# A change to a kernel

A Trainium2 kernel in Tile. Each change is traced through the code before it is run; then its result is given, and at the end why.

## The inputs

The reference program's inputs, by name, type and shape:

~~~text
L0_attn_hidden_states: float32 [16, 256, 128]
L0_attn_Wq: float32 [128, 128]
L0_attn_bq: float32 [128]
L0_attn_Wk: float32 [128, 128]
L0_attn_bk: float32 [128]
L0_attn_Wv: float32 [128, 128]
L0_attn_bv: float32 [128]
L0_attn_Wfq: float32 [128, 128]
L0_attn_bfq: float32 [128]
L0_attn_Wfk: float32 [128, 128]
L0_attn_bfk: float32 [128]
L0_ffn_norm_scale: float32 [128]
L0_ffn_gate_w: float32 [32, 128]
L0_ffn_gate_b: float32 [32]
L0_ffn_w1: float32 [32, 256, 128]
L0_ffn_b1: float32 [32, 256]
L0_ffn_w2: float32 [32, 128, 128]
L0_ffn_b2: float32 [32, 128]
~~~

## The kernel

This version passes the check below.

~~~python
import math
from collections import deque
from contextlib import ExitStack
import concourse.bass as bass
import concourse.tile as tile
from concourse import mybir
from concourse.masks import make_identity
from concourse._compat import with_exitstack
F32 = mybir.dt.float32
BF16 = mybir.dt.bfloat16
U32 = mybir.dt.uint32
I32 = mybir.dt.int32
AF = mybir.ActivationFunctionType
ALU = mybir.AluOpType
AX = mybir.AxisListType
PE = mybir.EngineType.PE
POOL = mybir.EngineType.Pool
PSUM = bass.MemoryType.PSUM
DRAM = bass.MemoryType.DRAM
P = 128
NJ = 4
TB = NJ * P
SEQ = 2
GB = 4
GJ = GB * NJ
NE = 32
TOPK = 4
NH = 16
HD = 8
KVW = P + NH
EW = 3 * P
RB = 5
assert P * TOPK + NE * (RB - 1) == P * RB
BW = RB * P
BT = 25
RT = BT * RB
NT = (GJ * P + NE * (BT - 1)) // BT
NT = -(-NT // NJ) * NJ
NQ = NT // NJ
NB = NT * BT
LIMIT = 7.0
ALPHA = 1.702
EPS = 1e-5
SILU_LIMIT = ALPHA * LIMIT / (1.0 + math.exp(-ALPHA * LIMIT))
NONE = -1.0e38
ROUND = 8388608.0
@with_exitstack
def kernel_body(
    ctx: ExitStack,
    tc: tile.TileContext,
    x: bass.AP,
    wq: bass.AP,
    wk: bass.AP,
    wv: bass.AP,
    wfq: bass.AP,
    wfk: bass.AP,
    bq: bass.AP,
    bk: bass.AP,
    bv: bass.AP,
    bfq: bass.AP,
    bfk: bass.AP,
    norm_scale: bass.AP,
    gate_w: bass.AP,
    gate_b: bass.AP,
    w1: bass.AP,
    b1: bass.AP,
    w2: bass.AP,
    b2: bass.AP,
    out: bass.AP,
):
    nc = tc.nc
    n_tok = x.shape[0]
    n_blk = n_tok // TB
    n_grp = n_blk // GB
    x_blk = x.rearrange("(b i p s) h -> b p i (s h)", i=SEQ, p=P, s=2)
    out_blk = out.rearrange("(b i p s) h -> b p i (s h)", i=SEQ, p=P, s=2)
    const = ctx.enter_context(tc.tile_pool(name="const", bufs=1))
    wpool = ctx.enter_context(tc.tile_pool(name="weights", bufs=1))
    grp = ctx.enter_context(tc.tile_pool(name="grp", bufs=2))
    tmp = ctx.enter_context(tc.tile_pool(name="tmp", bufs=2))
    small = ctx.enter_context(tc.tile_pool(name="small", bufs=2))
    ep = ctx.enter_context(tc.tile_pool(name="ep", bufs=2))
    dram = ctx.enter_context(tc.tile_pool(name="dram", bufs=1, space=DRAM))
    ps_h = ctx.enter_context(tc.tile_pool(name="ps_h", bufs=2, space=PSUM))
    ps_t = ctx.enter_context(tc.tile_pool(name="ps_t", bufs=2, space=PSUM))
    ps_o = ctx.enter_context(tc.tile_pool(name="ps_o", bufs=1, space=PSUM))
    ps_bg = ctx.enter_context(tc.tile_pool(name="ps_bg", bufs=3, space=PSUM))
    x_tiles = {}
    def load_x(b):
        xt = tmp.tile([P, NJ, P], F32, tag="rows", name=f"x_{b}", bufs=8)
        nc.sync.dma_start(xt.rearrange("p (i s) h -> p i (s h)", i=SEQ), x_blk[b])
        x_tiles[b] = xt
    for b in range(GB):
        load_x(b)
    def column(ap, name):
        t = const.tile([P, 1], F32, tag=name, name=name)
        nc.sync.dma_start(t, ap.rearrange("(p o) -> p o", o=1))
        return t
    def spread(ap, name, place=None):
        t = place
        if t is None:
            t = const.tile([P, ap.shape[0]], F32, tag=name, name=name)
        nc.sync.dma_start(t, ap.partition_broadcast(P))
        return t
    def square(ap, name, place=None):
        t = place
        if t is None:
            t = wpool.tile([P, P], F32, tag=name, name=name)
        nc.sync.dma_start(t, ap)
        return t
    ns_c = column(norm_scale, "ns_c")
    gate_sb = wpool.tile([P, NE], F32, tag="gate_sb", name="gate_sb")
    nc.sync.dma_start(gate_sb, gate_w)
    gb_s = spread(gate_b, "gb_s")
    b1_sb = tmp.tile([P, NE, 2], F32, tag="b1_sb", name="b1_sb", bufs=1)
    nc.sync.dma_start(b1_sb, b1)
    ident = const.tile([P, P], F32, tag="ident", name="ident")
    make_identity(nc, ident)
    def select(t, pattern, base, step):
        nc.gpsimd.affine_select(
            out=t, in_=t, compare_op=ALU.is_ge, fill=0.0,
            base=base, pattern=pattern, channel_multiplier=step,
        )
    upto_self = const.tile([P, 2, P], BF16, tag="upto_self", name="upto_self")
    nc.gpsimd.memset(upto_self, 1.0)
    select(upto_self[:, 0, :], [[1, P]], 0, -1)
    nc.vector.tensor_copy(upto_self[:, 1, :], ident)
    zero = tmp.tile([P, NJ * P], F32, tag="x1", name="zero", bufs=3)
    nc.gpsimd.memset(zero, 0.0)
    xs = [dram.tile([NB + GJ * P, BW], F32, tag=f"xs_{g}", name=f"xs_{g}") for g in range(n_grp)]
    ys = [dram.tile([NB, BW], F32, tag=f"ys_{g}", name=f"ys_{g}") for g in range(n_grp)]
    FILLS = NT // NJ // 2
    def cleared(g, pieces):
        part = NB * BW // P // (NT // NJ)
        rows = xs[g][0:NB, :].rearrange("n w -> (n w)").rearrange(
            "(p i c w) -> p i c w", p=P, i=FILLS, w=part
        )
        for i in pieces:
            nc.sync.dma_start(
                rows[:, i], zero[:, 0:part].unsqueeze(1).to_broadcast([P, 2, part])
            )
    w_sb = wpool.tile([P, NE, EW], F32, tag="w_sb", name="w_sb")
    for c in range(NE // 8):
        s = slice(c * 8, (c + 1) * 8)
        nc.sync.dma_start(w_sb[:, s, 0 : 2 * P], w1[:, s].rearrange("h e t f -> h e (t f)"))
    cleared(0, range(FILLS))
    for c in range(NE // 8):
        s = slice(c * 8, (c + 1) * 8)
        nc.sync.dma_start(w_sb[:, s, 2 * P : EW], w2[:, s])
    w_flat = w_sb.rearrange("p e c -> p (e c)")
    b2_sb = wpool.tile([P, P], F32, tag="b2_sb", name="b2_sb")
    for t in range(NJ):
        nc.sync.dma_start(b2_sb[t * NE : (t + 1) * NE, :], b2)
    banks = deque([(ps_bg, "bg")])
    def bank(name):
        pool, tag = banks[0]
        banks.rotate(-1)
        return pool.tile([P, TB], F32, tag=tag, name=name)
    wq_sb, wk_sb, wv_sb = square(wq, "wq_sb"), square(wk, "wk_sb"), square(wv, "wv_sb")
    fold_a, fold_b = (
        tmp.tile([P, RB, P], F32, tag="gt", name=f"fold_{i}", bufs=4) for i in range(2)
    )
    wfq_sb = square(wfq, "wfq_sb", fold_a[:, 0, :])
    wfk_sb = square(wfk, "wfk_sb", fold_a[:, 1, :])
    bq_c, bk_c = column(bq, "bq_c"), column(bk, "bk_c")
    bv_s = spread(bv, "bv_s", fold_a[:, 2, :])
    bfq_s = spread(bfq, "bfq_s", fold_a[:, 3, :])
    bfk_s = spread(bfk, "bfk_s", fold_a[:, 4, :])
    def transposed(src, name, pool=None, tag="bg"):
        width = src.shape[2]
        pt = (pool or ps_bg).tile([P, TB], F32, tag=tag, name=name)
        for j in range(NJ):
            nc.tensor.transpose(pt[:width, j * P : (j + 1) * P], src[:, j, :], ident)
        return pt
    less = fold_b[:, 0, :]
    nc.vector.tensor_scalar(less, ident, -1.0 / P, ns_c, ALU.add, ALU.mult)
    even = fold_b[:, 1, :]
    nc.gpsimd.memset(even, -1.0 / P)
    def folded(w, bias, chosen, name):
        width = bias.shape[1]
        pw = ps_h.tile([P, TB], F32, tag="ph", name=f"pw_{name}")[:, 0:width]
        nc.tensor.matmul(pw, less, w, start=True, stop=False)
        nc.tensor.matmul(pw, chosen, bias, start=False, stop=True)
        if len(w.shape) > 2:
            pw = pw.rearrange("p (e c) -> p e c", e=w.shape[1])
        nc.scalar.copy(w, pw)
    nc.vector.tensor_scalar(gb_s, gb_s, 1.0 / P, None, ALU.mult)
    folded(gate_sb, gb_s, ident, "gate")
    def fold_experts():
        for c in range(NE // 2):
            folded(
                w_sb[:, 2 * c : 2 * c + 2, 0 : 2 * P], b1_w.rearrange("p r f -> p (r f)"),
                pairs[c // (NE // 4)][:, c % (NE // 4), :], f"w{c}",
            )
        nc.vector.tensor_scalar(b2_sb, b2_sb, ALPHA, None, ALU.mult)
    def fold_attention():
        for w_a, b_a, w_b, b_b, name in (
            (wk_sb, bk_c, wfk_sb, bfk_s, "k"), (wq_sb, bq_c, wfq_sb, bfq_s, "q"),
        ):
            pw = ps_h.tile([P, TB], F32, tag="ph", name=f"pwa_{name}")
            nc.tensor.transpose(pw[:, 0:P], w_a, ident)
            c = small.tile([P, 1], F32, tag="wc", name=f"wc_{name}")
            nc.vector.tensor_reduce(c, pw[:, 0:P], AX.X, ALU.add)
            nc.vector.tensor_scalar(c, c, b_a, 1.0 / P, ALU.subtract, ALU.mult)
            wT = tmp.tile([P, P], F32, tag="wb", name=f"wT_{name}", bufs=1)
            nc.vector.tensor_scalar(wT, pw[:, 0:P], c, None, ALU.subtract)
            nc.tensor.matmul(pw[:, P : 2 * P], wT, w_b, start=True, stop=True)
            nc.vector.scalar_tensor_tensor(
                w_a, b_b, 1.0 / P, pw[:, P : 2 * P], ALU.mult, ALU.add
            )
        pw = ps_h.tile([P, TB], F32, tag="ph", name="pwa_v")
        nc.tensor.matmul(
            pw[:, 0:P], even, wv_sb, start=True, stop=True
        )
        wv_b = tmp.tile([P, P], F32, tag="wb", name="wv_b", bufs=1)
        nc.vector.scalar_tensor_tensor(wv_b, bv_s, 1.0 / P, pw[:, 0:P], ALU.mult, ALU.add)
        nc.vector.tensor_tensor(wv_sb, wv_sb, wv_b, ALU.add)
    def moments(srcs, name):
        n = len(srcs) * NJ
        bufs = 2 if len(srcs) == 1 else 1
        stats = small.tile(
            [P, n, nc.vector.BN_STATS_DIM], F32, tag=f"stats{n}", name=f"st_{name}", bufs=bufs
        )
        mv = small.tile(
            [P, n, nc.vector.BN_AGGR_DIM], F32, tag=f"mv{n}", name=f"mv_{name}", bufs=bufs
        )
        for j in range(n):
            nc.vector.bn_stats(stats[:, j, :], srcs[j // NJ][:, j % NJ, :])
            nc.vector.bn_aggr(mv[:, j, :], stats[:, j, :])
        return mv
    def coefficients(srcs, name):
        mv = moments(srcs, name)
        mean, var = mv[:, :, 0], mv[:, :, 1]
        n = len(srcs) * NJ
        bufs = 2 if len(srcs) == 1 else 1
        def new(tag, k):
            return small.tile([P, k, n], F32, tag=f"{tag}{n}", name=f"{tag}_{name}", bufs=bufs)
        rr, sq, ra, co = new("rr", 2), new("sq", 2), new("ra", 1)[:, 0, :], new("co", 4)
        nc.vector.tensor_scalar(rr[:, 0, :], var, EPS, None, ALU.add)
        nc.vector.reciprocal(ra, rr[:, 0, :])
        nc.vector.tensor_tensor(ra, ra, var, ALU.mult)
        nc.vector.tensor_scalar(rr[:, 1, :], ra, EPS, None, ALU.add)
        nc.scalar.activation(sq, rr, AF.Sqrt)
        nc.vector.reciprocal(rr, sq)
        nc.vector.tensor_tensor(co[:, 0, :], rr[:, 0, :], rr[:, 1, :], ALU.mult)
        nc.vector.tensor_tensor(co[:, 1, :], co[:, 0, :], mean, ALU.mult)
        nc.vector.tensor_scalar(co[:, 1, :], co[:, 1, :], -1.0, 1.0, ALU.mult, ALU.add)
        nc.vector.tensor_scalar(co[:, 2, :], rr[:, 0, :], 0.5, 1.0, ALU.mult, ALU.add)
        nc.vector.scalar_tensor_tensor(
            co[:, 3, :], rr[:, 0, :], -0.5, mean, ALU.mult, ALU.mult
        )
        return co
    class Block:
        pass
    class Group:
        def __init__(self, g, name):
            self.g, self.name = g, name
            self.blocks = []
            self.n = grp.tile([P, GB], BF16, tag="n", name=f"n_{name}", bufs=3)
            self.row = grp.tile([P, 2, GJ], U32, tag="row", name=f"row_{name}", bufs=3)
        def held(self, b, tag, shape, dtype, bufs):
            t = grp.tile(shape, dtype, tag=tag, name=f"{tag}_{self.name}{b}", bufs=bufs)
            setattr(self.blocks[b], tag, t)
        def enter(self, b):
            self.blocks.append(Block())
            self.held(b, "tn", [P, NJ, P], F32, GB + 1)
            self.blocks[b].xr = dram.tile(
                [P, NJ * P], F32, tag=f"xr_{self.name}{b}", name=f"xr_{self.name}{b}"
            )
            self.held(b, "rank", [P, P], BF16, 2 * GB + 2)
            self.held(b, "combT", [P, P], F32, 2 * GB + 2)
            return self.blocks[b]
        def sort(self, b):
            self.held(b, "seg", [P, P], F32, 2 * GB + 2)
            self.held(b, "seg_b", [P, P], BF16, 2 * GB + 2)
            self.held(b, "off", [P, P], BF16, 2 * GB + 2)
            return self.blocks[b]
    def split(src, dtype, engine, tag, name, bufs=1):
        dst = tmp.tile([P, NJ, P], dtype, tag=tag, name=f"{tag}_{name}", bufs=bufs)
        if engine is nc.scalar:
            for t in range(NJ):
                engine.mul(dst[:, t, :], src, own[:, t : t + 1])
        else:
            engine.tensor_tensor(
                dst, src.unsqueeze(1).to_broadcast([P, NJ, P]),
                own.unsqueeze(2).to_broadcast([P, NJ, P]), ALU.mult,
            )
        return dst
    def route(st, src, b, co):
        name = f"{st.name}{b}"
        k = st.enter(b)
        tn = k.tn
        for j in range(NJ):
            nc.vector.tensor_scalar(
                tn[:, j, :], src[:, j, :], co[:, 0, j : j + 1], co[:, 1, j : j + 1],
                ALU.mult, ALU.add,
            )
        yield
        pt = transposed(tn, f"pt_{name}")
        tT = tmp.tile([P, TB], F32, tag="cols", name=f"tT_{name}", bufs=6)
        nc.scalar.copy(tT, pt)
        xr = tmp.tile([P, NJ, P], F32, tag="xr", name=f"xr_{name}", bufs=3)
        for j in range(NJ):
            nc.scalar.activation(
                xr[:, j, :], src[:, j, :], AF.Identity, scale=co[:, 2, j : j + 1],
                bias=co[:, 3, j : j + 1],
            )
        nc.scalar.dma_start(k.xr, xr.rearrange("p j h -> p (j h)"))
        yield
        pgate = bank(f"pgate_{name}").rearrange("p (j e) -> p j e", j=NJ)
        for j in range(NJ):
            nc.tensor.matmul(
                pgate[:, j, 0:NE], tT[:, j * P : (j + 1) * P], gate_sb, start=True, stop=True
            )
        g = small.tile([P, NJ, NE + TOPK], F32, tag="gates", name=f"gates_{name}")
        nc.gpsimd.memset(g[:, :, NE:], NONE)
        nc.scalar.copy(g[:, :, 0:NE], pgate[:, :, 0:NE])
        yield
        v8 = small.tile([P, NJ, 8], F32, tag="v8", name=f"v8_{name}")
        left = small.tile([P, NJ, NE + TOPK], F32, tag="left", name=f"left_{name}")
        for j in range(NJ):
            nc.vector.max(v8[:, j, :], g[:, j, 0:NE])
        nc.vector.memset(v8[:, :, TOPK:], NONE)
        for j in range(NJ):
            nc.vector.match_replace(left[:, j, :], v8[:, j, :], g[:, j, :], 2.0 * NONE)
        m = small.tile([P, NJ, NE], BF16, tag="m", name=f"m_{name}")
        nc.vector.tensor_tensor(m, left[:, :, 0:NE], g[:, :, 0:NE], ALU.not_equal)
        comb = small.tile([P, NJ, NE], F32, tag="comb", name=f"comb_{name}")
        nc.vector.tensor_tensor(
            comb, g[:, :, 0:NE], v8[:, :, 0:1].to_broadcast([P, NJ, NE]), ALU.subtract
        )
        nc.scalar.activation(comb, comb, AF.Exp)
        yield
        prank = bank(f"prank_{name}")
        nc.tensor.matmul(
            prank[:, 0 : 2 * P], m.rearrange("p j e -> p (j e)"),
            upto_self.rearrange("p c t -> p (c t)"), start=True, stop=True,
        )
        n = small.tile([P, 1], F32, tag="n32", name=f"n32_{name}")
        nc.vector.tensor_scalar(
            n, prank[:, P - 1 : P], 1.0 / RB, (RB - 1) / (2.0 * RB), ALU.mult, ALU.add
        )
        nc.vector.tensor_scalar(st.n[:, b : b + 1], n, ROUND, ROUND, ALU.add, ALU.subtract)
        mT = small.tile([P, P], BF16, tag="mT", name=f"mT_{name}")
        nc.scalar.copy(mT, prank[:, P : 2 * P])
        nc.vector.tensor_tensor(k.rank, prank[:, 0:P], mT, ALU.mult)
        nc.vector.tensor_tensor(comb, comb, m, ALU.mult)
        ws = small.tile([P, NJ], F32, tag="ws", name=f"ws_{name}")
        nc.vector.tensor_reduce(ws, comb, AX.X, ALU.add)
        nc.vector.reciprocal(ws, ws)
        nc.vector.tensor_scalar(ws, ws, 0.5 / ALPHA, None, ALU.mult)
        nc.vector.tensor_tensor(
            comb, comb, ws.unsqueeze(2).to_broadcast([P, NJ, NE]), ALU.mult
        )
        yield
        pc = bank(f"pc_{name}")
        nc.tensor.transpose(pc[:, 0:P], comb.rearrange("p j e -> p (j e)"), ident)
        nc.scalar.copy(k.combT, pc[:, 0:P])
        yield
    scattered = {}
    def dispatch(st):
        name, n = st.name, st.n
        nx = small.tile([P, GB + 1], BF16, tag="nx", name=f"nx_{name}")
        nc.vector.memset(nx[:, 0:1], 0.0)
        with nc.allow_low_precision("whole numbers up to 128"):
            for b in range(GB):
                nc.vector.tensor_tensor(
                    nx[:, b + 1 : b + 2], nx[:, b : b + 1], n[:, b : b + 1], ALU.add
                )
        pq = bank(f"pq_{name}")
        nc.tensor.matmul(pq[:, 0:GB], tri, n, start=True, stop=True)
        nc.tensor.matmul(pq[:, 8 : 8 + GB], same, nx[:, 0:GB], start=True, stop=False)
        nc.tensor.matmul(pq[:, 8 : 8 + GB], late, n, start=False, stop=True)
        nc.tensor.matmul(pq[:, 16:18], same, nx[:, GB - 1 : GB + 1], start=True, stop=True)
        lo = small.tile([P, GB], F32, tag="lo", name=f"lo_{name}")
        hi = small.tile([P, GB], F32, tag="hi", name=f"hi_{name}")
        at = small.tile([P, GB], F32, tag="at", name=f"at_{name}")
        nc.vector.tensor_copy(lo, pq[:, 0:GB])
        nc.vector.tensor_tensor(hi, lo, n, ALU.add)
        nc.vector.tensor_tensor(at, pq[:, 8 : 8 + GB], lo, ALU.subtract)
        nt = small.tile([P, 2], F32, tag="nt", name=f"nt_{name}")
        nc.vector.tensor_scalar(
            nt, pq[:, 16:18], 1.0 / BT, (BT - 1) / (2.0 * BT), ALU.mult, ALU.add
        )
        nt_b = small.tile([P, 2], BF16, tag="nt_b", name=f"nt_b_{name}")
        with nc.allow_low_precision("whole numbers up to 32"):
            nc.vector.tensor_scalar(nt_b, nt, ROUND, ROUND, ALU.add, ALU.subtract)
        pf = bank(f"pf_{name}")
        for c in range(2):
            nc.tensor.matmul(
                pf[:, 2 * c : 2 * c + 2], first_exp[:, c, :], nt_b, start=True, stop=True
            )
        f = small.tile([P, 4], F32, tag="f", name=f"f_{name}")
        nc.vector.tensor_copy(f, pf[:, 0:4])
        nc.vector.scalar_tensor_tensor(
            at, f[:, 1:2].to_broadcast([P, GB]), float(BT), at, ALU.mult, ALU.add
        )
        pick = small.tile([P, GB, 2 * NJ], F32, tag="pick", name=f"pick_{name}")
        nc.vector.tensor_copy(pick[:, :, NJ:], own.unsqueeze(1).to_broadcast([P, GB, NJ]))
        nc.vector.tensor_tensor(
            pick[:, :, 0:NJ], at.unsqueeze(2).to_broadcast([P, GB, NJ]),
            own.unsqueeze(1).to_broadcast([P, GB, NJ]), ALU.mult,
        )
        yield
        past = small.tile([NE, NT], BF16, tag="past", name=f"past_{name}")
        nc.vector.tensor_scalar(past, iota_f[:NE, 0:NT], f[:NE, 3:4], None, ALU.is_ge)
        pex = bank(f"pex_{name}")
        nc.tensor.matmul(pex[:, 0:NT], ones[:NE, :], past, start=True, stop=True)
        st.at_w = small.tile([P, NT], I32, tag="at_w", name=f"at_w_{name}")
        ex = small.tile([P, NT], F32, tag="ex", name=f"ex_{name}")
        nc.vector.tensor_scalar(ex, pex[:, 0:NT], float(NE - 1), None, ALU.min)
        nc.vector.tensor_scalar(st.at_w, ex, float(EW), None, ALU.mult)
        yield
        sc = []
        for b in range(GB):
            js = slice(b * NJ, (b + 1) * NJ)
            k = st.sort(b)
            seg = k.seg
            nc.vector.tensor_scalar(seg, iota_f, lo[:, b : b + 1], None, ALU.is_ge)
            nc.vector.scalar_tensor_tensor(
                seg, iota_f, hi[:, b : b + 1], seg, ALU.is_lt, ALU.mult
            )
            nc.vector.scalar_tensor_tensor(
                k.off, iota_f, lo[:, b : b + 1], seg, ALU.subtract, ALU.mult
            )
            nc.scalar.copy(k.seg_b, seg)
            pi = bank(f"pi_{name}{b}")
            nc.tensor.matmul(pi[:, 0 : 2 * NJ], seg, pick[:, b, :], start=True, stop=True)
            num = small.tile([P, 2, NJ], F32, tag="num", name=f"num_{name}{b}")
            nc.vector.tensor_scalar(num[:, 0, :], pi[:, 0:NJ], self_f, None, ALU.add)
            nc.vector.scalar_tensor_tensor(
                num[:, 1, :], pi[:, NJ : 2 * NJ], 0.0, spare[:, js], ALU.is_equal, ALU.mult
            )
            nc.vector.tensor_tensor(num[:, 1, :], num[:, 1, :], num[:, 0, :], ALU.add)
            nc.vector.tensor_copy(st.row[:, :, js], num)
            yield
            rank4 = split(k.rank, BF16, nc.vector, "rank4", f"{name}{b}")
            pa = bank(f"pa_{name}{b}").rearrange("p (j c) -> p j c", j=NJ)
            for t in range(NJ):
                nc.tensor.matmul(
                    pa[:, t, :], rank4[:, t, :], k.seg_b, start=True, stop=False
                )
                nc.tensor.matmul(pa[:, t, :], minus[:, t, :], k.off, start=False, stop=True)
            for t in range(NJ):
                j = b * NJ + t
                o = tmp.tile([P, RB, P], F32, tag="o", name=f"o_{name}{j}")
                nc.vector.tensor_tensor(
                    o, pa[:, t, :].unsqueeze(1).to_broadcast([P, RB, P]),
                    place.unsqueeze(2).to_broadcast([P, RB, P]), ALU.is_equal,
                )
                s = tmp.tile([P, RB, P], F32, tag="s", name=f"s_{name}{j}", bufs=3)
                p0 = bank(f"p0_{name}{j}").rearrange("p (r h) -> p r h", h=P)
                p1 = bank(f"p1_{name}{j}")
                for r in range(RB):
                    nc.tensor.matmul(
                        p0[:, r, :] if r < 4 else p1[:, 0:P], o[:, r, :], k.tn[:, t, :],
                        start=True, stop=True,
                    )
                nc.scalar.copy(s[:, 0:4, :], p0)
                nc.scalar.copy(s[:, 4, :], p1[:, 0:P])
                ins = nc.gpsimd.indirect_dma_start(
                    out=xs[st.g][:, :],
                    out_offset=bass.IndirectOffsetOnAxis(ap=st.row[:, 1, j : j + 1], axis=0),
                    in_=s.rearrange("p r h -> p (r h)"),
                    in_offset=None,
                )
                for other in sc:
                    tc.declare_no_dep(
                        ins.ins, other.ins, reason="blocks of a group are all different"
                    )
                sc.append(ins)
                yield
        scattered[name] = sc
    def loaded(tab, q, engine, top):
        _, vals = nc.values_load_multi_w_load_instructions(
            tab[0:1, q * NJ : (q + 1) * NJ], engines=[engine],
            min_val=0, max_val=top, skip_runtime_bounds_check_because="made on the chip from at most NE - 1",
        )
        return vals
    def experts(st, beside):
        name, g = st.name, st.g
        xs_q = xs[g][0:NB, :].rearrange("(q j n) (r h) -> q j (n r) h", j=NJ, n=BT, r=RB)
        ys_q = ys[g].rearrange("(q j n) (r h) -> q j (n r) h", j=NJ, n=BT, r=RB)
        xT, w1_q, hw = {}, {}, {}
        parts = slice(0, RT // 16 * 16), slice(RT // 16 * 16, RT)
        def enter(q):
            xq = ep.tile([RT, NJ, P], F32, tag="xq", name=f"xq_{name}_{q}", bufs=2)
            for rows in parts:
                nc.sync.dma_start(xq[rows], xs_q[q].rearrange("j m h -> m j h")[rows])
            at = loaded(st.at_w, q, POOL, (NE - 1) * EW)
            w1_q[q] = []
            for c in range(2):
                w = ep.tile([P, 2, 2 * P], F32, tag="w1", name=f"w1_{name}_{q}_{c}", bufs=5)
                for s in range(2):
                    nc.gpsimd.tensor_copy(
                        w[:, s, :], w_flat[:, bass.ds(at[2 * c + s], 2 * P)]
                    )
                w1_q[q].append(w)
            pt = ps_t.tile([P, NJ, P], F32, tag="tp", name=f"pxT_{name}_{q}")
            for t in range(NJ):
                nc.tensor.transpose(pt[:, t, 0:RT], xq[:, t, :], ident[:RT, :RT])
            xT[q] = ep.tile([P, NJ, RT], F32, tag="xT", name=f"xT_{name}_{q}")
            nc.scalar.copy(xT[q], pt[:, :, 0:RT])
        def first(q):
            a = ep.tile([P, NJ, RT], F32, tag="a", name=f"a_{name}_{q}")
            lin = ep.tile([P, NJ, RT], F32, tag="lin", name=f"lin_{name}_{q}", bufs=1)
            x_q, w_q = xT.pop(q), w1_q.pop(q)
            for c in range(2):
                ph = ps_h.tile([P, 2, 2, P], F32, tag="ph", name=f"ph_{name}_{q}_{c}")
                ts = slice(2 * c, 2 * c + 2)
                for s in range(2):
                    for part in range(2):
                        nc.tensor.matmul(
                            ph[:, part, s, 0:RT], w_q[c][:, s, part * P : (part + 1) * P],
                            x_q[:, 2 * c + s, :], start=True, stop=True,
                        )
                nc.scalar.activation(a[:, ts, :], ph[:, 0, :, 0:RT], AF.Silu, scale=ALPHA)
                nc.vector.tensor_scalar(
                    lin[:, ts, :], ph[:, 1, :, 0:RT], LIMIT + 1.0, 1.0 - LIMIT,
                    ALU.min, ALU.max,
                )
            nc.vector.scalar_tensor_tensor(a, a, SILU_LIMIT, lin, ALU.min, ALU.mult)
            hw[q] = a
        def second(q):
            at = loaded(st.at_w, q, PE, (NE - 1) * EW)
            hT = hw.pop(q)
            po = ps_o.tile([P, NJ, P], F32, tag="po", name=f"po_{name}_{q}")
            for t in range(NJ):
                nc.tensor.matmul(
                    po[:RT, t, :], hT[:, t, :], w_flat[:, bass.ds(at[t] + 2 * P, P)],
                    start=True, stop=True,
                )
            yq = ep.tile([RT, NJ, P], F32, tag="yq", name=f"yq_{name}_{q}", bufs=2)
            nc.scalar.copy(yq, po[:RT])
            for rows in parts:
                nc.sync.dma_start(ys_q[q].rearrange("j m h -> m j h")[rows], yq[rows])
        enter(0)
        for q in range(NQ + 1):
            if q + 1 < NQ:
                enter(q + 1)
            if q < NQ:
                first(q)
            if q > 0:
                second(q - 1)
            beside()
    def combined(st, b, tag):
        name = f"{st.name}{b}"
        k = st.blocks[b]
        rank4 = split(k.rank, BF16, nc.vector, "rank4", f"c{name}")
        comb4 = split(k.combT, F32, nc.scalar, "comb4", name, 2)
        xr = tmp.tile([P, NJ, P], F32, tag="xr", name=f"xri_{name}", bufs=3)
        nc.sync.dma_start(xr.rearrange("p j h -> p (j h)"), k.xr)
        got = []
        for t in range(NJ):
            j = b * NJ + t
            gt = tmp.tile([P, RB, P], F32, tag="gt", name=f"gt_{st.name}{j}", bufs=4)
            nc.gpsimd.indirect_dma_start(
                out=gt.rearrange("p r h -> p (r h)"),
                out_offset=None,
                in_=ys[st.g][:, :],
                in_offset=bass.IndirectOffsetOnAxis(ap=st.row[:, 0, j : j + 1], axis=0),
            )
            got.append(gt)
        def flat(a):
            return a.rearrange("p t c -> p (t c)")
        pa, pw = bank(f"pa_{name}"), bank(f"pwb_{name}")
        nc.tensor.matmul(pa, k.seg_b, flat(rank4), start=True, stop=False)
        nc.tensor.matmul(pa, k.off, flat(minus), start=False, stop=True)
        nc.tensor.matmul(pw, k.seg, flat(comb4), start=True, stop=True)
        wb = tmp.tile([P, NJ * P], F32, tag="wb", name=f"wb_{name}", bufs=1)
        nc.scalar.copy(wb, pw)
        yield
        pu = bank(f"pu_{name}").rearrange("p (j h) -> p j h", j=NJ)
        for i in range(2):
            ts = slice(2 * i * P, 2 * (i + 1) * P)
            u = tmp.tile([P, RB, 2, P], F32, tag="u", name=f"u_{name}{i}", bufs=2)
            for r in range(RB):
                nc.vector.scalar_tensor_tensor(
                    flat(u[:, r]), pa[:, ts], float(r + 1), wb[:, ts], ALU.is_equal, ALU.mult
                )
            yield
            for s in range(2):
                t = 2 * i + s
                for r in range(RB):
                    nc.tensor.matmul(
                        pu[:, t, :], u[:, r, s, :], got[t][:, r, :], start=(r == 0), stop=False
                    )
                nc.tensor.matmul(pu[:, t, :], comb4[:, t, :], b2_sb, start=False, stop=True)
                yield
        r = tmp.tile([P, NJ, P], F32, tag=tag, name=f"{tag}_{name}", bufs=3)
        nc.vector.tensor_tensor(r, pu, xr, ALU.add)
        yield r
    def softmaxed(hT, w, name, sums):
        pl = bank(f"plog_{name}").rearrange("p (j e) -> p j e", j=NJ)
        for j in range(NJ):
            nc.tensor.matmul(pl[:, j, :], hT[:, j * P : (j + 1) * P], w, start=True, stop=True)
        nm = small.tile([P, NJ], F32, tag="nm", name=f"nm_{name}")
        nc.vector.tensor_reduce(nm, pl, AX.X, ALU.max, negate=True)
        z = tmp.tile([P, NJ, P], F32, tag="rows", name=f"z_{name}", bufs=8)
        for j in range(NJ):
            nc.scalar.activation(
                z[:, j, :], pl[:, j, :], AF.Exp, bias=nm[:, j : j + 1],
                accum_out=None if sums is None else sums[:, j : j + 1],
            )
        return z
    def attention(x1, name):
        mv = moments([x1], f"a{name}")
        rs = small.tile([P, NJ], F32, tag="rs", name=f"rs_{name}")
        sh = small.tile([P, NJ], F32, tag="sh", name=f"sh_{name}")
        nc.vector.tensor_scalar(rs, mv[:, :, 1], EPS, None, ALU.add)
        nc.scalar.activation(rs, rs, AF.Sqrt)
        nc.vector.reciprocal(rs, rs)
        nc.vector.tensor_tensor(sh, mv[:, :, 0], rs, ALU.mult)
        nc.vector.tensor_scalar(sh, sh, -1.0, 1.0, ALU.mult, ALU.add)
        h = tmp.tile([P, NJ, P], F32, tag="rows", name=f"h_{name}", bufs=8)
        for j in range(NJ):
            nc.vector.tensor_scalar(
                h[:, j, :], x1[:, j, :], rs[:, j : j + 1], sh[:, j : j + 1],
                ALU.mult, ALU.add,
            )
        yield
        ph = transposed(h, f"ph_{name}")
        hT = tmp.tile([P, TB], F32, tag="cols", name=f"hT_{name}", bufs=6)
        nc.scalar.copy(hT, ph)
        yield
        zs = small.tile([P, NJ], F32, tag="zs", name=f"zs_{name}")
        k = softmaxed(hT, wk_sb, f"k{name}", zs)
        nc.vector.reciprocal(zs, zs)
        yield
        pv = bank(f"pv_{name}").rearrange("p (j e) -> p j e", j=NJ)
        for j in range(NJ):
            nc.tensor.matmul(
                pv[:, j, :], hT[:, j * P : (j + 1) * P], wv_sb, start=True, stop=True
            )
        v = tmp.tile([P, NJ, KVW], F32, tag="v", name=f"v_{name}", bufs=2)
        nc.vector.tensor_copy(v[:, :, P:KVW], zs.unsqueeze(2).to_broadcast([P, NJ, NH]))
        nc.vector.tensor_tensor(
            v[:, :, 0:P], pv, zs.unsqueeze(2).to_broadcast([P, NJ, P]), ALU.mult
        )
        yield
        q = softmaxed(hT, wq_sb, f"q{name}", None)
        yield
        pkv = bank(f"pkv_{name}")[:, 0 : SEQ * KVW].rearrange("p (i c) -> p i c", i=SEQ)
        for i in range(SEQ):
            for s in range(2):
                nc.tensor.matmul(
                    pkv[:, i, :], k[:, 2 * i + s, :], v[:, 2 * i + s, :],
                    start=(s == 0), stop=(s == 1),
                )
        kv = tmp.tile([P, SEQ, KVW], F32, tag="kv", name=f"kv_{name}")
        nc.vector.tensor_tensor(
            kv, pkv, mask.unsqueeze(1).to_broadcast([P, SEQ, KVW]), ALU.mult
        )
        yield
        pq = transposed(q, f"pq_{name}")
        qT = tmp.tile([P, TB], F32, tag="cols", name=f"qT_{name}", bufs=6)
        nc.scalar.copy(qT, pq)
        yield
        x2 = tmp.tile([P, NJ, P], F32, tag="rows", name=f"x2_{name}", bufs=8)
        for i in range(SEQ):
            pctx = bank(f"pctx_{name}_{i}")[:, 0 : 2 * KVW].rearrange("p (s c) -> p s c", s=2)
            for s in range(2):
                j = 2 * i + s
                nc.tensor.matmul(
                    pctx[:, s, :], qT[:, j * P : (j + 1) * P], kv[:, i, :],
                    start=True, stop=True,
                )
            rd = small.tile([P, 2, NH], F32, tag="rd", name=f"rd_{name}_{i}")
            nc.vector.reciprocal(rd, pctx[:, :, P:KVW])
            x2i = x2[:, 2 * i : 2 * i + 2, :]
            nc.vector.tensor_tensor(
                x2i.rearrange("p s (n d) -> p s n d", d=HD),
                pctx[:, :, 0:P].rearrange("p s (n d) -> p s n d", d=HD),
                rd.unsqueeze(3).to_broadcast([P, 2, NH, HD]),
                ALU.mult,
            )
            nc.vector.tensor_tensor(x2i, x2i, x1[:, 2 * i : 2 * i + 2, :], ALU.add)
            yield
        yield x2
    waiting = deque()
    def step(n=1):
        for _ in range(n):
            while waiting:
                try:
                    next(waiting[0])
                    break
                except StopIteration:
                    waiting.popleft()
    def finish():
        while waiting:
            step()
    first = [Group(g, f"f{g}") for g in range(n_grp)]
    last = {}
    def staggered(chains, gap, most=2):
        chains = deque(chains)
        going = deque()
        while chains or going:
            if chains and len(going) < most and (not going or going[-1][1] >= gap):
                going.append([chains.popleft(), 0])
            for c in list(going):
                try:
                    next(c[0])
                    c[1] += 1
                    yield
                except StopIteration:
                    going.remove(c)
    def routes(g, gap, most):
        srcs = []
        for b in range(GB):
            if g > 0:
                load_x(g * GB + b)
            srcs.append(x_tiles.pop(g * GB + b))
        co = coefficients(srcs, f"f{g}")
        yield
        def block(b):
            if g > 0:
                cleared(g, range(b * FILLS // GB, (b + 1) * FILLS // GB))
            yield from route(first[g], srcs[b], b, co[:, :, b * NJ : (b + 1) * NJ])
        yield from staggered((block(b) for b in range(GB)), gap, most)
    def enter(g):
        yield from routes(g, 2, 2)
        yield from dispatch(first[g])
    def middle(g):
        last[g] = Group(g, f"l{g}")
        def block(b):
            for x1 in combined(first[g], b, "x1"):
                yield
            for x2 in attention(x1, f"{g}{b}"):
                yield
            yield from route(last[g], x2, b, coefficients([x2], f"l{g}{b}"))
        yield from staggered((block(b) for b in range(GB)), 12)
        yield from dispatch(last[g])
    def leave(g):
        def block(b):
            for y in combined(last[g], b, "x1"):
                yield
            nc.sync.dma_start(
                out_blk[g * GB + b], y.rearrange("p (i s) h -> p i (s h)", i=SEQ)
            )
            yield
        yield from staggered((block(b) for b in range(GB)), 3)
    banks.extend([(ps_t, "tp"), (ps_bg, "bg"), (ps_o, "po"), (ps_bg, "bg"), (ps_t, "tp")])
    nc.vector.tensor_scalar(b1_sb[:, :, 1], b1_sb[:, :, 1], 1.0, None, ALU.add)
    pb1 = bank("pb1")
    nc.tensor.transpose(pb1[: 2 * NE, 0:P], b1_sb.rearrange("p e t -> p (e t)"), ident)
    b1_t = tmp.tile([2 * NE, P], F32, tag="wb", name="b1_t", bufs=1)
    nc.vector.tensor_scalar(b1_t, pb1[: 2 * NE, 0:P], 1.0 / P, None, ALU.mult)
    part = const.tile([2 * NE, 4], F32, tag="part", name="part")
    nc.vector.tensor_reduce(
        part, ident[: 2 * NE, 0 : 2 * NE].rearrange("p (c r) -> p r c", r=4), AX.X, ALU.add
    )
    pair = const.tile([2 * NE, NE // 2], F32, tag="pair", name="pair")
    nc.vector.tensor_reduce(
        pair, ident[: 2 * NE, 0 : 2 * NE].rearrange("p (c r) -> p c r", r=4), AX.X, ALU.add
    )
    b1_w = tmp.tile([2 * NE, 4, P], F32, tag="comb4", name="b1_w", bufs=2)
    nc.gpsimd.tensor_tensor(
        b1_w, b1_t.unsqueeze(1).to_broadcast([2 * NE, 4, P]),
        part.unsqueeze(2).to_broadcast([2 * NE, 4, P]), ALU.mult,
    )
    pairs = []
    for i in range(2):
        pr = tmp.tile([2 * NE, NE // 4, P], F32, tag="u", name=f"pairs_{i}", bufs=2)
        nc.gpsimd.tensor_copy(
            pr,
            pair[:, i * NE // 4 : (i + 1) * NE // 4].unsqueeze(2).to_broadcast(
                [2 * NE, NE // 4, P]
            ),
        )
        pairs.append(pr)
    waiting.append(routes(0, 1, GB))
    finish()
    fold_experts()
    iota_f = const.tile([P, P], F32, tag="iota_f", name="iota_f")
    iota_u = const.tile([P, P], U32, tag="iota_u", name="iota_u")
    nc.gpsimd.iota(iota_u, pattern=[[1, P]], base=0, channel_multiplier=0)
    nc.vector.tensor_copy(iota_f, iota_u)
    place = const.tile([P, RB], F32, tag="place", name="place")
    nc.vector.tensor_scalar(place, iota_f[:, 0:RB], 1.0, None, ALU.add)
    self_f = const.tile([P, 1], F32, tag="self_f", name="self_f")
    spare = const.tile([P, GJ], F32, tag="spare", name="spare")
    self_u = const.tile([P, 1], U32, tag="self_u", name="self_u")
    nc.gpsimd.iota(self_u, pattern=[[0, 1]], base=0, channel_multiplier=1)
    nc.vector.tensor_copy(self_f, self_u)
    nc.vector.tensor_scalar(spare, iota_f[:, 0:GJ], float(P), float(NB), ALU.mult, ALU.add)
    ones = const.tile([P, P], BF16, tag="ones", name="ones")
    nc.gpsimd.memset(ones, 1.0)
    tri = const.tile([P, P], BF16, tag="tri", name="tri")
    same = const.tile([P, P], BF16, tag="same", name="same")
    late = const.tile([P, P], BF16, tag="late", name="late")
    first_exp = const.tile([P, 2, P], BF16, tag="first_exp", name="first_exp")
    nc.gpsimd.memset(tri, 1.0)
    nc.gpsimd.memset(same, 0.0)
    nc.gpsimd.memset(late, 0.0)
    nc.gpsimd.memset(first_exp, 1.0)
    tri_v = tri.rearrange("p (t e) -> p t e", t=NJ)
    select(tri_v, [[NE, NJ], [1, NE]], -1, -1)
    select(tri_v, [[-NE, NJ], [0, NE]], 0, 1)
    for t in range(NJ):
        for u in range(NJ):
            nc.gpsimd.affine_select(
                out=same[:, t * NE : (t + 1) * NE], in_=same[:, t * NE : (t + 1) * NE],
                compare_op=ALU.not_equal, fill=1.0,
                base=-u * NE, pattern=[[-1, NE]], channel_multiplier=1,
            )
            if u < t:
                nc.gpsimd.affine_select(
                    out=late[:, t * NE : (t + 1) * NE], in_=late[:, t * NE : (t + 1) * NE],
                    compare_op=ALU.not_equal, fill=1.0,
                    base=-u * NE, pattern=[[-1, NE]], channel_multiplier=1,
                )
    for c in range(2):
        v = first_exp[:, c, :].rearrange("p (t e) -> p t e", t=NJ)
        select(v, [[0, NJ], [1, NE]], c - 1, -1)
    own = const.tile([P, NJ], F32, tag="own", name="own")
    nc.gpsimd.memset(own, 1.0)
    select(own, [[-NE, NJ]], 0, 1)
    select(own, [[NE, NJ]], NE - 1, -1)
    minus = const.tile([P, NJ, P], BF16, tag="minus", name="minus")
    nc.vector.tensor_scalar(
        minus, own.unsqueeze(2).to_broadcast([P, NJ, P]), -float(RB), None, ALU.mult
    )
    mask = const.tile([P, KVW], F32, tag="mask", name="mask")
    nc.gpsimd.memset(mask, 1.0)
    for part, inner in ((mask[:, 0:P], HD), (mask[:, P:KVW], 1)):
        nc.gpsimd.affine_select(
            out=part, in_=part, compare_op=ALU.is_ge, fill=0.0,
            base=0, pattern=[[-HD, NH], [0, inner]], channel_multiplier=1,
        )
        nc.gpsimd.affine_select(
            out=part, in_=part, compare_op=ALU.is_ge, fill=0.0,
            base=HD - 1, pattern=[[HD, NH], [0, inner]], channel_multiplier=-1,
        )
    waiting.append(dispatch(first[0]))
    finish()
    banks.clear()
    banks.append((ps_bg, "bg"))
    fold_attention()
    beside = [enter(1), middle(0), middle(1), leave(0)]
    steps = [2, 5, 5, 2]
    for i in range(2 * n_grp):
        waiting.append(beside[i])
        experts(first[i] if i < n_grp else last[i - n_grp], lambda: step(steps[i]))
        finish()
    waiting.append(leave(1))
    finish()
_PRE = "L0_attn_"
_FFN = "L0_ffn_"
_OUT = (16, 256, 128)
def _laid_out(np, inputs):
    def get(name):
        return np.asarray(inputs[name])
    e, f2, h = get(_FFN + "w1").shape
    f = f2 // 2
    return {
        "x": get(_PRE + "hidden_states").reshape(-1, h),
        "wq": get(_PRE + "Wq").T,
        "wk": get(_PRE + "Wk").T,
        "wv": get(_PRE + "Wv").T,
        "wfq": get(_PRE + "Wfq").T,
        "wfk": get(_PRE + "Wfk").T,
        "bq": get(_PRE + "bq"),
        "bk": get(_PRE + "bk"),
        "bv": get(_PRE + "bv"),
        "bfq": get(_PRE + "bfq"),
        "bfk": get(_PRE + "bfk"),
        "norm_scale": get(_FFN + "norm_scale"),
        "gate_w": get(_FFN + "gate_w").T,
        "gate_b": get(_FFN + "gate_b"),
        "w1": get(_FFN + "w1").reshape(e, f, 2, h).transpose(3, 0, 2, 1),
        "b1": get(_FFN + "b1").reshape(e, f, 2).transpose(1, 0, 2),
        "w2": get(_FFN + "w2").transpose(2, 0, 1),
        "b2": get(_FFN + "b2"),
    }
def kernel(**inputs):
    import numpy as _np
    import concourse.bacc as _bacc
    import concourse.tile as _tile
    from concourse import mybir as _mybir
    from concourse.bass_utils import run_bass_kernel_spmd as _run
    nc = _bacc.Bacc("TRN2", target_bir_lowering=False, num_devices=1)
    arrays, args = {}, []
    for name, a in _laid_out(_np, inputs).items():
        a = _np.ascontiguousarray(a)
        arrays[f"in_{name}_dram"] = a
        args.append(
            nc.dram_tensor(
                f"in_{name}_dram", a.shape, _mybir.dt.from_np(a.dtype), kind="ExternalInput"
            ).ap()
        )
    n, s, h = _OUT
    args.append(
        nc.dram_tensor("out_0_dram", (n * s, h), _mybir.dt.float32, kind="ExternalOutput").ap()
    )
    with _tile.TileContext(nc) as tc:
        kernel_body(tc, *args)
    r = _run(nc, [arrays], core_ids=[0])
    return r.results[0]["out_0_dram"].reshape(_OUT)
~~~

## The check

Each version is built for the chip and then run in the instruction-level simulator with its race detector on. The run must end, and the outputs must be finite and agree with the reference within bounds. A version can fail by a data race, a semaphore race, a deadlock, NaN or inf, wrong values, a read of memory that it has not written, or a refusal by the build. The simulator fills memory that was never written with NaN and refuses most reads of bytes that still belong to an earlier tile. Tile gives a tile its slot at its first write; tiles of one tag take their slots in the order in which the code first writes them, while other ready work may be reordered; a deadlock over slots is found when the kernel is built.

## Change 1, to the kernel above

~~~diff
--- before.py
+++ after.py
@@ -82,9 +82,9 @@
     ep = ctx.enter_context(tc.tile_pool(name="ep", bufs=2))
     dram = ctx.enter_context(tc.tile_pool(name="dram", bufs=1, space=DRAM))
     ps_h = ctx.enter_context(tc.tile_pool(name="ps_h", bufs=2, space=PSUM))
-    ps_t = ctx.enter_context(tc.tile_pool(name="ps_t", bufs=2, space=PSUM))
+    ps_t = ctx.enter_context(tc.tile_pool(name="ps_t", bufs=1, space=PSUM))
     ps_o = ctx.enter_context(tc.tile_pool(name="ps_o", bufs=1, space=PSUM))
-    ps_bg = ctx.enter_context(tc.tile_pool(name="ps_bg", bufs=3, space=PSUM))
+    ps_bg = ctx.enter_context(tc.tile_pool(name="ps_bg", bufs=4, space=PSUM))
     x_tiles = {}
     def load_x(b):
         xt = tmp.tile([P, NJ, P], F32, tag="rows", name=f"x_{b}", bufs=8)
@@ -228,6 +228,18 @@
             nc.vector.bn_stats(stats[:, j, :], srcs[j // NJ][:, j % NJ, :])
             nc.vector.bn_aggr(mv[:, j, :], stats[:, j, :])
         return mv
+    def inverse_root(v, y, t):
+        nc.vector.tensor_scalar(
+            t.bitcast(I32), v.bitcast(I32), 1, None, ALU.logical_shift_right
+        )
+        nc.vector.tensor_scalar(
+            y.bitcast(I32), t.bitcast(I32), -1.0, float(0x5F3759DF), ALU.mult, ALU.add
+        )
+        for _ in range(3):
+            nc.vector.scalar_tensor_tensor(t, y, -0.5, v, ALU.mult, ALU.mult)
+            nc.vector.tensor_tensor(t, t, y, ALU.mult)
+            nc.vector.scalar_tensor_tensor(y, t, 1.5, y, ALU.add, ALU.mult)
+        return y
     def coefficients(srcs, name):
         mv = moments(srcs, name)
         mean, var = mv[:, :, 0], mv[:, :, 1]
@@ -235,13 +247,13 @@
         bufs = 2 if len(srcs) == 1 else 1
         def new(tag, k):
             return small.tile([P, k, n], F32, tag=f"{tag}{n}", name=f"{tag}_{name}", bufs=bufs)
-        rr, sq, ra, co = new("rr", 2), new("sq", 2), new("ra", 1)[:, 0, :], new("co", 4)
+        rr, it, co = new("rr", 2), new("it", 2), new("co", 4)
+        ra = it[:, 0, :]
         nc.vector.tensor_scalar(rr[:, 0, :], var, EPS, None, ALU.add)
         nc.vector.reciprocal(ra, rr[:, 0, :])
         nc.vector.tensor_tensor(ra, ra, var, ALU.mult)
         nc.vector.tensor_scalar(rr[:, 1, :], ra, EPS, None, ALU.add)
-        nc.scalar.activation(sq, rr, AF.Sqrt)
-        nc.vector.reciprocal(rr, sq)
+        rr = inverse_root(rr, new("iy", 2), it)
         nc.vector.tensor_tensor(co[:, 0, :], rr[:, 0, :], rr[:, 1, :], ALU.mult)
         nc.vector.tensor_tensor(co[:, 1, :], co[:, 0, :], mean, ALU.mult)
         nc.vector.tensor_scalar(co[:, 1, :], co[:, 1, :], -1.0, 1.0, ALU.mult, ALU.add)
@@ -590,12 +602,14 @@
         r = tmp.tile([P, NJ, P], F32, tag=tag, name=f"{tag}_{name}", bufs=3)
         nc.vector.tensor_tensor(r, pu, xr, ALU.add)
         yield r
-    def softmaxed(hT, w, name, sums):
+    def logits(hT, w, name):
         pl = bank(f"plog_{name}").rearrange("p (j e) -> p j e", j=NJ)
         for j in range(NJ):
             nc.tensor.matmul(pl[:, j, :], hT[:, j * P : (j + 1) * P], w, start=True, stop=True)
-        nm = small.tile([P, NJ], F32, tag="nm", name=f"nm_{name}")
+        nm = small.tile([P, NJ], F32, tag="nm", name=f"nm_{name}", bufs=4)
         nc.vector.tensor_reduce(nm, pl, AX.X, ALU.max, negate=True)
+        return pl, nm
+    def exponentials(pl, nm, name, sums):
         z = tmp.tile([P, NJ, P], F32, tag="rows", name=f"z_{name}", bufs=8)
         for j in range(NJ):
             nc.scalar.activation(
@@ -607,9 +621,9 @@
         mv = moments([x1], f"a{name}")
         rs = small.tile([P, NJ], F32, tag="rs", name=f"rs_{name}")
         sh = small.tile([P, NJ], F32, tag="sh", name=f"sh_{name}")
-        nc.vector.tensor_scalar(rs, mv[:, :, 1], EPS, None, ALU.add)
-        nc.scalar.activation(rs, rs, AF.Sqrt)
-        nc.vector.reciprocal(rs, rs)
+        va = mv[:, :, 1]
+        nc.vector.tensor_scalar(va, mv[:, :, 1], EPS, None, ALU.add)
+        inverse_root(va, rs, sh)
         nc.vector.tensor_tensor(sh, mv[:, :, 0], rs, ALU.mult)
         nc.vector.tensor_scalar(sh, sh, -1.0, 1.0, ALU.mult, ALU.add)
         h = tmp.tile([P, NJ, P], F32, tag="rows", name=f"h_{name}", bufs=8)
@@ -624,7 +638,12 @@
         nc.scalar.copy(hT, ph)
         yield
         zs = small.tile([P, NJ], F32, tag="zs", name=f"zs_{name}")
-        k = softmaxed(hT, wk_sb, f"k{name}", zs)
+        k_log = logits(hT, wk_sb, f"k{name}")
+        yield
+        q_log = logits(hT, wq_sb, f"q{name}")
+        yield
+        k = exponentials(*k_log, f"k{name}", zs)
+        q = exponentials(*q_log, f"q{name}", None)
         nc.vector.reciprocal(zs, zs)
         yield
         pv = bank(f"pv_{name}").rearrange("p (j e) -> p j e", j=NJ)
@@ -637,8 +656,6 @@
         nc.vector.tensor_tensor(
             v[:, :, 0:P], pv, zs.unsqueeze(2).to_broadcast([P, NJ, P]), ALU.mult
         )
-        yield
-        q = softmaxed(hT, wq_sb, f"q{name}", None)
         yield
         pkv = bank(f"pkv_{name}")[:, 0 : SEQ * KVW].rearrange("p (i c) -> p i c", i=SEQ)
         for i in range(SEQ):
@@ -739,7 +756,7 @@
             )
             yield
         yield from staggered((block(b) for b in range(GB)), 3)
-    banks.extend([(ps_t, "tp"), (ps_bg, "bg"), (ps_o, "po"), (ps_bg, "bg"), (ps_t, "tp")])
+    banks.extend([(ps_bg, "bg"), (ps_o, "po"), (ps_bg, "bg"), (ps_bg, "bg"), (ps_t, "tp")])
     nc.vector.tensor_scalar(b1_sb[:, :, 1], b1_sb[:, :, 1], 1.0, None, ALU.add)
     pb1 = bank("pb1")
     nc.tensor.transpose(pb1[: 2 * NE, 0:P], b1_sb.rearrange("p e t -> p (e t)"), ident)
@@ -770,9 +787,8 @@
         pairs.append(pr)
     waiting.append(routes(0, 1, GB))
     finish()
-    fold_experts()
     iota_f = const.tile([P, P], F32, tag="iota_f", name="iota_f")
-    iota_u = const.tile([P, P], U32, tag="iota_u", name="iota_u")
+    iota_u = fold_b[:, 2, :].bitcast(U32)
     nc.gpsimd.iota(iota_u, pattern=[[1, P]], base=0, channel_multiplier=0)
     nc.vector.tensor_copy(iota_f, iota_u)
     place = const.tile([P, RB], F32, tag="place", name="place")
@@ -833,6 +849,7 @@
         )
     waiting.append(dispatch(first[0]))
     finish()
+    fold_experts()
     banks.clear()
     banks.append((ps_bg, "bg"))
     fold_attention()
~~~

### Trace

1. Hunks in order.
- H1: `ps_t` (tag "tp") 2→1 bank; `ps_bg` (tag "bg") 3→4 banks.
- H2: new `inverse_root`: VectorE shift and mult/add on I32 views, three Newton trips.
- H3: `coefficients`: tags "sq", "ra" gone; "it", "iy" ([P,2,n]) new; `ra` is `it[:, 0, :]`.
- H4: `softmaxed` split into `logits` and `exponentials`; "nm" bufs 4.
- H5: `attention`: EPS added in place in `mv[:, :, 1]`; `rs`, `sh` serve as y and t.
- H6/H7: both logit banks are held across yields; q moves before `pv`; yields 1 → 3 here, one removed later.
- H8: new startup rotation of `banks`.
- H9: `iota_u` is a U32 view of `fold_b[:, 2, :]`; `fold_experts()` moves after `dispatch(first[0])`.

2. PSUM total: ps_h 2 + ps_t 1 + ps_o 1 + ps_bg 4 = 8 banks, as before. Tile bytes per partition, before slots are padded to 32 B: `iota_u` frees 512 B; "it"+"iy" replace "sq"+"ra" at 64 B more for n=16 and 2×16 B for n=4; "nm" adds 32 B. The net is a decrease.

3. `inverse_root` values. v = 1.0 is 0x3F800000; the shift gives 0x1FC00000; 0x5F3759DF − 0x1FC00000 = 0x3F7759DF ≈ 0.966. The Trainium skill, "DVE: scalar operands, raw-bit mode, write accounting and state across instructions", says logical shifts are exact in raw-bit mode and the ALU is fp32, inexact past 2^24. Values near 2^30 round to 128 units, a relative seed error near 128/2^23, negligible against the 3.4% seed error. Each trip: t = −0.5·y·v, t = t·y, y = (t+1.5)·y, which is Newton's step. Errors run 3.4e-2 → 1.7e-3 → 4.6e-6 → rounding. v ≥ EPS > 0, so the sign bit is clear. The shift amount 1 is an integer immediate; its encoding is not printed and is not guessed at. All operands are SBUF, partition 0, 4-byte.

4. Aliases. In `coefficients`, `ra` is last read by `tensor_scalar(rr[:, 1, :], ra, EPS...)` before `t.bitcast(I32)` overwrites all of `it`. Both halves of `rr` are written before the shift reads them. The returned y carries 1/sqrt, as old `rr` did. In `attention`, `va` is the strided variance column; the mean column is untouched for `tensor_tensor(sh, mv[:, :, 0], rs...)`, which overwrites the scratch `sh` after the last trip. Every read has its writer.

5. `iota_u`. `fold_b` rows 0 and 1 are `less` and `even`; row 2 has no other user. `iota` writes 128 U32, `tensor_copy(iota_f, iota_u)` reads them. `fold_b` ("gt", 4 slots) lives to `fold_attention`, and the first `gt_` tiles come in `middle(0)`, later.

6. Moved `fold_experts`. It reads `less`, `b1_w` ("comb4", 2 slots), `pairs` ("u", 2 slots). Does `dispatch(first[0])` need those tags? It takes "rank4", "o", "s", "pick"; "comb4" and "u" appear only in `combined`. `w_sb` is first read in `experts`, `b2_sb` in `combined`, both after the new call. `b1_t` ("wb") is released by the `b1_w` product. The move leaves data flow intact.

7. Startup rotation: [bg, bg, po, bg, bg, tp]. pb1→bg; pgate0..3→bg, po, bg, bg; then tp, bg, ... Each route bank is written and read within one step. In `dispatch`, `pa` is held through four t trips taking p0/p1. Count: pb1 is call 0; routes take 12 (1–12); pq, pf, pex 13–15; per block 10 calls: pi, pa, eight more. pa calls: 17, 27, 37, 47; mod 6: 5, 3, 1, 5. So pa of blocks 0 and 3 is on "tp", now one slot.

8. Follow pa_f00 on tp (call 17). p0/p1 calls: t=0: 18,19; t=1: 20,21; t=2: 22,23; t=3: 24,25. Call 23 mod 6 = 5: p1 of t=2 is also "tp". p1(t=2) needs the single slot held by `pa`. `pa` is released after its last reader, `tensor_tensor(o, pa[:, 3, :]...)` at t=3. Does that o need p1(t=2)? "o" has `tmp` bufs 2: o(t=3) needs the slot of o(t=1), whose readers are matmuls into calls 20 (po) and 21 (bg), both obtainable: po was last call 14 (pf), released. So o(3) can be written while o(2) waits, provided Tile moves it ahead. o(2) takes o(0)'s slot, o(3) takes o(1)'s; tag order is kept. VectorE has no dependence on p1(2). Then `pa` releases and p1(2) proceeds. Other ready work may be reordered, so no cycle is forced here.

9. The routing order could shift the count? Each route calls `bank` three times; `transposed` uses `ps_bg` directly. 12 holds regardless of interleave. Block 3 (call 47) repeats step 8 with call 53. Block 1: pa on bg (27), p's 28–35: bg, tp, bg, bg, po, bg, bg, tp; three spare bg slots suffice. The old rotation had pa at 17 on tp also, with two slots; the new one depends on the hoist of o(3).

10. Single "tp" in `experts`: `pt` of enter(q) is read only by `scalar.copy(xT[q], ...)`. xT has 2 slots: xT(q+1) needs xT(q−1), released by first(q−1), written earlier. One slot only serialises.

11. "bg" in `middle`, 4 slots, two blocks, gap 12. Steps of a block: combined: 1 (pa, pw), 2 (pu named, u0), 3–4, 5 (u1, pa's last read), 6–7, 8 (pu read). Attention: 9 h, 10 ph, 11 k_log, 12 q_log, 13 exps, 14 pv, 15 pkv, 16 pq, 17–18 pctx, 19, route 20–25. Block B starts when A has 12 steps: A holds k_log, q_log. The round that appends B runs A13 first, which reads both; then B1 takes pa, pw. Pairs are A(n+12), B(n): B holds at most two banks (pa, pu, or later k_log, q_log); A one transient: 3. Block C starts after A ends (25 steps plus stop), when B has about 13–14 steps, past its exps. So held logits never overlap another block's pa/pu in code order; the peak is below 4.

12. "rows" (8 slots): h, z_k, z_q, x2 per block; h is released at step 10; during middle(0), enter(1) has finished. z_q comes before v rather than after; the peak per block stays 3. "cols": hT now dies at pv. "nm" holds 2 per block of 4. Fine on counts.

13. Removed ScalarE Sqrt carried VectorE↔ScalarE waits on `rr`, `sq` and `rs`; the chain is now all VectorE, with Tile tracking the tile dependencies. `reciprocal(zs, zs)` still follows the four accumulating activations.

14. Weighing. No wrong read, bank overflow or numeric fault appears. The riskiest new access is p1 at call 23 wanting the single "tp" slot held by `pa`; it closes because "o" has two slots and `tensor_tensor(o, pa[:, t, :]...)` at t=3 waits only on t=1. A build deadlock there is possible, as is a refusal of the I32 arithmetic; neither is certain. The forecast is a pass.

Verdict before the run: it passes the check (chance of passing: 66 in 100).

### Result

The version passed the check. It also gave the right result on a Trainium2 chip.

## Why change 1 passed

A near version deadlocked:

~~~text
DeadlockException: Deadlock detected!
Tile pick_l0_5723 (needed by I-5724, InstTensorCopy from kernel.py::411) is waiting for a slot of tag 'pick' of pool 'small' (bufs=2); all of that tag's slots are held by pick_f0_626, pick_f1_2207.
Tile gates_f12_1778 (needed by I-1779, InstMemset from kernel.py::328) is waiting for a slot of tag 'gates' of pool 'small' (bufs=2); all of that tag's slots are held by gates_f10_1287, gates_f11_1530.
Tile p1_f00_666 (needed by I-671, InstMatmult from kernel.py::467) is waiting for a slot of tag 'tp' of pool 'ps_t' (bufs=1); all of that tag's slots are held by pa_f00_653.
[cut]
~~~

From that version to this one (the hunks that bear on the fault; 5 others are left out):

~~~diff
--- before.py
+++ after.py
@@ -752,5 +757,5 @@
             yield
         yield from staggered((block(b) for b in range(GB)), 3)
-    banks.extend([(ps_t, "tp"), (ps_bg, "bg"), (ps_o, "po"), (ps_bg, "bg"), (ps_t, "tp")])
+    banks.extend([(ps_bg, "bg"), (ps_o, "po"), (ps_bg, "bg"), (ps_bg, "bg"), (ps_t, "tp")])
     nc.vector.tensor_scalar(b1_sb[:, :, 1], b1_sb[:, :, 1], 1.0, None, ALU.add)
     pb1 = bank("pb1")
~~~

The tight place is the single "tp" bank in the startup `dispatch(first[0])`. Counting `bank` calls from pb1 = 0, `pa_f00` is call 17, and the p0/p1 tiles of trips t=0..3 are calls 18–25. With six entries, "tp" recurs at call 23.

In `banks.extend([(ps_bg, "bg"), (ps_o, "po"), (ps_bg, "bg"), (ps_bg, "bg"), (ps_t, "tp")])`, "tp" stands only at index 5 of the six entries (the starting "bg" is index 0), so only p1 of t=2 waits for `pa`. The last reader of `pa` is `o` at t=3. With `tmp` bufs 2 it needs the slot of o(1), whose matmuls go to calls 20 (po) and 21 (bg). It runs, `pa` is released, and p1 proceeds.

The near version kept the old list, with "tp" at indices 1 and 5 and one slot. Call 19, p1 of t=0, also lands on "tp". The r=4 matmul that reads o(0) waits for `pa`; o(2) can take o(1)'s slot, but its own r=4 matmul goes to call 23, "tp" again; both "o" slots are then held, and `pa` needs o(3) to be read out. The message names this pair: `p1_f00_666` waiting on 'tp' held by `pa_f00_653`. The 'pick' and 'gates' waits are likely downstream.

The rule is Tile's: slots come at first write, in code order per tag, and other ready work may move. The counts come from the code. That deadlock is found at build, so no program results.

The trace in hindsight. Step 8 decided it: it counted calls 17 and 23 onto "tp" and closed the wait through the two "o" slots. It leaned on Tile moving o(3) ahead; the pass settles that, and the doubt over the I32 arithmetic left open in steps 3 and 14.

Step 2 stands: before padding, 64 B, 2×16 B and the 32 B of "nm" add 128 B, against the 512 B freed by `iota_u`. Step 12 is false: "the peak per block stays 3". The peak is 2, before and after the change: `h` is last read by its transposes before z_k is written, and `x2` is first written only after `pkv` and `pq` have read z_k and z_q. The overcount errs on the safe side and does not touch the verdict.

Step 7 is wrong in one point of order: the staggered routes put the `pgate` tiles at calls 1, 2, 4 and 7, so the first "tp" (call 5, `pc` of block 0) comes before the last `pgate`, not after it. The banks it names for them and the count of 12 hold.

To carry over. When a PSUM pool in a rotating bank list is cut to one slot, number the `bank` calls modulo the list length. For each tile held across a loop, check that a later tile of the same tag does not block, through a two-slot SBUF tag, the held tile's last reader.
